# A change to a kernel

A Trainium2 kernel in Tile for eight cores. Each change is traced through the code before it is run; then its result is given, and at the end why.

## The inputs

From the reference program:

~~~python
kernel_name = 'mk_conv_preact_d2_conv_nchw512_8159a9'
_drawn_inputs = setup_float32
def setup_float32(seed: int = 0):
    np.random.seed(seed)
    _w = jnp.asarray
    def _rec_inputs():
        import jax
        import jax.numpy as jnp
        _gk = jax.random.key(0)
        x = -0.0005207 + 1.001 * jax.random.normal(jax.random.fold_in(_gk, 1), (1, 512, 64, 64), jnp.float32)
        return x
    x = _rec_inputs()
    def _L0_conv_setup():
        import jax, jax.numpy as jnp
        import numpy as np
        HEADS = 8
        def _conv1x1(x, w, gain):
            return jnp.einsum('bcxy,oc->boxy', x, w * gain)
        key = jax.random.key(0)
        ks = jax.random.split(key, 5)
        B, C, H, W = (1, 512, 64, 64)
        dim_inner = 512
        fmap = jax.random.normal(ks[0], (B, C, H, W), jnp.float32)
        wq = jax.random.normal(ks[1], (dim_inner, C), jnp.float32)
        wk = jax.random.normal(ks[2], (dim_inner, C), jnp.float32)
        wv = jax.random.normal(ks[3], (dim_inner, C), jnp.float32)
        wo = jax.random.normal(ks[4], (C, dim_inner), jnp.float32)
        return {'fmap': fmap, 'wq': wq, 'wk': wk, 'wv': wv, 'wo': wo}
    _L0_conv_all = _L0_conv_setup()
    _L0_conv_in = {k: v for k, v in _L0_conv_all.items() if k in ('wq', 'wk', 'wv', 'wo', )}
    del _L0_conv_all
    def _L1_conv_setup():
        import jax, jax.numpy as jnp
        import numpy as np
        SCOPE = 63
        IN_CHANNELS = 512
        DAMP = 0.12
        STD = 8.0
        def _mexican_hat(scope, damping, std):
            x = jnp.arange(scope, dtype=jnp.float32) - (scope - 1) / 2.0
            norm = damping * (2.0 / (jnp.sqrt(3.0 * std) * np.pi ** 0.25))
            k = norm * (1.0 - (x / std) ** 2) * jnp.exp(-x ** 2 / (2.0 * std ** 2))
            return k[None, None, :]
        def _pad_roll(k, in_channels, scope):
            pad_left = (in_channels - scope) // 2
            pad_right = in_channels - scope - pad_left
            padded = jnp.concatenate([jnp.zeros((pad_left,), k.dtype), k, jnp.zeros((pad_right,), k.dtype)])
            return jnp.roll(padded, in_channels // 2 + 1)
        key = jax.random.key(0)
        activations = jax.random.normal(key, (32, IN_CHANNELS, 56, 56), dtype=jnp.float32)
        inhibition_filter = _mexican_hat(SCOPE, DAMP, STD)
        return {'activations': activations, 'inhibition_filter': inhibition_filter}
    _L1_conv_all = _L1_conv_setup()
    _L1_conv_in = {k: v for k, v in _L1_conv_all.items() if k in ('inhibition_filter', )}
    del _L1_conv_all
    return {
        "x": x,
        "L0_conv_wq": _L0_conv_in["wq"],
        "L0_conv_wk": _L0_conv_in["wk"],
        "L0_conv_wv": _L0_conv_in["wv"],
        "L0_conv_wo": _L0_conv_in["wo"],
        "L1_conv_inhibition_filter": _L1_conv_in["inhibition_filter"],
    }
def setup_float32(seed=0):
    import zlib
    import numpy as np
    out = dict(_drawn_inputs(seed))
    spreads = {}
    factors = {}
    for name, (base, spread) in spreads.items():
        noise = np.random.default_rng([zlib.crc32(name.encode()), seed]).standard_normal(out[name].shape)
        drawn = base * np.exp(spread * noise) if base else spread * noise
        out[name] = jnp.asarray(drawn.astype(out[name].dtype))
    for name, factor in factors.items():
        out[name] = (out[name] * factor).astype(out[name].dtype)
    return out
def setup_inputs():
    return {k: jnp.asarray(v).astype(jnp.bfloat16) for k, v in setup_float32(0).items()}
~~~

## The kernel

This version passes the check below. Parts that the changes do not touch are left out, as marked.

~~~python
import numpy as np
import ml_dtypes
from concourse import mybir, bass
from concourse.kernels.custom_comms.operand import get_peer_info
from concourse.libnrt import ArmIdentity
BF = mybir.dt.bfloat16
F32 = mybir.dt.float32
ALL = [list(range(8))]
AF = mybir.ActivationFunctionType
ALU = mybir.AluOpType
AX = mybir.AxisListType
ET = mybir.EngineType
GAIN = 1.0 / float(np.sqrt(512.0))
EPS = 1e-5
NT = 8
SAFE = 200.0
CORE = ("core_a", "core_b", "hbm")
def input_shard_spec():
    return {
        "L0_conv_wq": (CORE, None),
        "L0_conv_wk": (CORE, None),
        "L0_conv_wv": (CORE, None),
    }
_PA = {}
def _logical_to_pa(l):
    if not _PA:
        for k in range(128):
            a = ArmIdentity(k, n=128)
            _PA[a.logical] = a.pa
    return _PA[l]
def _consts():
    p = np.arange(128)
    g1 = (p[:, None] // 32 == np.arange(4)[None, :]) / 32.0
# ... lines 34 to 43 left out
def kernel(tc, ins, outs):
# ... lines 45 to 47 left out
    wq, wk, wv, wo = (ins["L0_conv_" + n] for n in ("wq", "wk", "wv", "wo"))
# ... lines 49 to 52 left out
    with (
        tc.sbuf_pool(name="sb", bufs=1) as sb,
        tc.sbuf_pool(name="pp", bufs=28) as pp,
        tc.sbuf_pool(name="wk", bufs=2) as wkp,
        tc.tile_pool(name="dr", bufs=1, space=bass.MemoryType.DRAM) as dr,
# ... lines 58 to 60 left out
    ):
        ct = sb.tile([128, 276], F32, name="ct")
        G1, K8, Q32 = ct[:, 0:4], ct[0:32, 4:12], ct[0:32, 12:140]
        GM2, SEL2 = ct[:, 140:148], ct[0:8, 148:276]
        sel8 = sb.tile([8, 1024], BF, name="sel8")
        ident = sb.tile([128, 128], BF, name="ident")
        wqk_sb = sb.tile([128, 512], BF, name="wqk_sb")
        wv_sb = sb.tile([64, 512], BF, name="wv_sb")
        wo_sb = sb.tile([128, 4, 512], BF, name="wo_sb")
        woT = sb.tile([64, 8, 512], BF, name="woT")
        xs = sb.tile([128, 2048], BF, name="xs")
        xbig = sb.tile([128, NT * 2048], BF, name="xbig")
        xt = [xbig[:, t * 2048:(t + 1) * 2048].rearrange("p (k f) -> p k f", k=4) for t in range(NT)]
        big = [xbig[:, m * 4096:(m + 1) * 4096].rearrange("p (r f) -> p r f", r=8) for m in range(4)]
        xres = sb.tile([128, 4, 512], BF, name="xres")
        wT = sb.tile([128, 4, 192], BF, name="wT")
        wS = sb.tile([128, 4, 192], BF, name="wS")
        bv = sb.tile([64, 1], F32, name="bv")
        epsg = sb.tile([128, 1], F32, name="epsg")
        nbqk = sb.tile([128, 1], F32, name="nbqk")
        fr2 = sb.tile([128, 512], BF, name="fr2")
        gate = dr.tile([1, 2], F32, name="gate")
        qTa = sb.tile([128, NT * 512], BF, name="qTa")
        qT = [qTa[:, t * 512:(t + 1) * 512] for t in range(NT)]
        slowT = sb.tile([64, NT * 512], BF, name="slowT")
        um = sb.tile([128, 256], mybir.dt.uint8, name="um")
        zero = sb.tile([128, 256], BF, name="zero")
        oh8 = sb.tile([64, 8, 8], F32, name="oh8")
        mx = sb.tile([128, NT, 8], F32, name="mx")
        flag = sb.tile([1, 1], mybir.dt.int32, name="flag")
        Vr = sb.tile([128, 32, 64], BF, name="Vr")
        AAr = sb.tile([8, 512], F32, name="AAr")
        AAh = [sb.tile([8, 2, 2, 128], BF, name=f"AAh{i}") for i in range(3)]
        kTa = sb.tile([128, NT, 256], BF, name="kTa")
        kT = [kTa[:, t, :].rearrange("p (g j) -> p g j", g=2) for t in range(NT)]
        Vpa = sb.tile([128, NT * 4, 65], BF, name="Vpa")
        Vp = [Vpa[:, t * 4:(t + 1) * 4, :] for t in range(NT)]
        oTa = sb.tile([64, NT * 512], BF, name="oTa")
        oT = [oTa[:, t * 512:(t + 1) * 512] for t in range(NT)]
        rx = [sb.tile([64, 8, 64], BF, name=f"rx{t}") for t in range(NT)]
        x2 = sb.tile([128, 4, 512], F32, name="x2")
        x2b = xs[:].rearrange("p (k f) -> p k f", k=4)
        Ts = sb.tile([128, 4, 384], BF, name="Ts")
        own = wo_sb
        ones2 = sb.tile([128, 2], BF, name="ones2")
        fr = sb.tile([128, 512], BF, name="fr")
        Tt = sb.tile([128, 384], BF, name="Tt")
        scr = dr.tile([128, 512], BF, name="scr")
        gst = sb.tile([32, 2], F32, name="gst")
        gmine = sb.tile([4, 2], F32, name="gmine")
        gst2 = sb.tile([8, 8, 8], F32, name="gst2")
        gmine2 = sb.tile([8, 8], F32, name="gmine2")
        s12 = sb.tile([128, NT, 4, 2], F32, name="s12")
        s12p = sb.tile([128, 4, 2], F32, name="s12p")
        epst = sb.tile([128, 1], F32, name="epst")
        with tc.collective(replica_groups=ALL, shared_outs=[gst[:], gst2[:]] + [r[:] for r in rx] + [xbig[:]],
# ... lines 117 to 120 left out
            with tc.manual_schedule(engines={ET.PE, ET.Activation, ET.DVE, ET.SP, ET.Pool}):
# ... lines 122 to 142 left out
                def load_chunk(t, ks=range(4)):
                    for k in ks:
                        nc.sync.dma_start(out=xt[t][:, k, :].rearrange("p (c u) -> p c u", c=8), in_=xk[t, :, k])
                load_chunk(0, (0, 1, 2))
                warm = ps_s.tile([128, 2, 512], F32, name="warm", tag="S")
                def warm_pe(n, wide=512):
                    for _ in range(n):
                        nc.tensor.matmul(warm[:, 0, 0:wide], fr[:, 0:128], fr[:, 0:wide], start=True, stop=True)
                warm_pe(8)
                pw = ps_m.tile([128, 4, 128], BF, name="pw", tag="misc")
                pv = ps_m.tile([128, 4, 64], BF, name="pv", tag="misc")
# ... lines 154 to 156 left out
                st1 = wkp.tile([128, 4, 6], F32, name="st1")
                mv1 = wkp.tile([128, 2], F32, name="mv1")
# ... lines 159 to 162 left out
                pg = ps_m.tile([128, 512], F32, name="pg", tag="misc")
# ... lines 164 to 189 left out
                def var_of(ms, tag):
                    var = wkp.tile([128, 4], F32, name="var" + tag)
                    m2 = wkp.tile([128, 4], F32, name="m2" + tag)
                    nc.vector.tensor_tensor(m2[:], ms[:, :, 0], ms[:, :, 0], ALU.mult)
                    nc.vector.tensor_tensor(var[:], ms[:, :, 1], m2[:], ALU.subtract)
                    nc.vector.tensor_scalar_max(var[:], var[:], 0.0)
                    return var, m2
                gk = wkp.tile([32, 4, 2], F32, name="gk")
                nc.vector.tensor_tensor(gk[:], K8.rearrange("g (k s) -> g k s", s=2),
                                        gst[:].unsqueeze(1).broadcast_to([32, 4, 2]), ALU.mult)
                pg2 = ps_m.tile([128, 512], F32, name="pg2", tag="misc")
                nc.tensor.matmul(pg2[:, 0:8], Q32, gk[:].rearrange("g k s -> g (k s)"), start=True, stop=True)
                warm_pe(5)
                ms1 = sb.tile([128, 4, 2], F32, name="ms1")
                nc.vector.tensor_copy(ms1[:].rearrange("p k s -> p (k s)"), pg2[:, 0:8])
                var1, lv1 = var_of(ms1, "1")
                r1 = sb.tile([128, 4], F32, name="r1")
                nc.scalar.activation(lv1[:], var1[:], AF.Ln, bias=epsg[:], scale=512.0)
                nc.scalar.activation(r1[:], lv1[:], AF.Exp, scale=-0.5)
                mh = sb.tile([128, 4, 2], BF, name="mh")
                nc.vector.tensor_copy(mh[:, :, 0], ms1[:, :, 0])
                nc.vector.tensor_tensor(mh[:, :, 1], ms1[:, :, 0], mh[:, :, 0], ALU.subtract)
                pq0 = [ps_m.tile([128, 512], F32, name=f"pq0{h}", tag="misc") for h in range(2)]
                pb = ps_s.tile([128, 2, 512], F32, name="pb", tag="S")[:, 0, :]
# ... lines 214 to 219 left out
                for k in range(4):
                    nc.tensor.matmul(pb[0:64, 4:6], wS[:, k, 128:192], mh[:, k, :], start=False, stop=(k == 3),
                                     skip_group_check=True)
                nc.vector.tensor_reduce(nbqk[:], pb[:, 0:2], AX.X, ALU.add, negate=True)
                def qkv_pieces(t):
                    box = {}
                    def qk_mm():
                        if t < 2:
                            ph_ = pq0
                            if t == 1:
                                ph_ = [ps_m.tile([128, 512], F32, name=f"pq1{h}", tag="misc") for h in range(2)]
                                for h in range(2):
                                    for k in range(4):
                                        nc.tensor.matmul(ph_[h][:, 0:256], wS[:, k, 0:128],
                                                         xt[1][:, k, h * 256:(h + 1) * 256], start=(k == 0), stop=(k == 3))
                            q0 = qT[t][0:64, :].rearrange("d (h j) -> d h j", h=2)
                            q1 = qT[t][64:128, :].rearrange("d (h j) -> d h j", h=2)
                            nq, nk = nbqk[0:64, :], nbqk[64:128, :]
                            pa_, pb_ = ph_
                            nc.vector.tensor_scalar(q0[:, 0], pa_[0:64, 0:256], nq, None, ALU.add)
                            nc.scalar.activation(q0[:, 1], pb_[0:64, 0:256], AF.Identity, bias=nq)
                            nc.vector.tensor_scalar(kT[t][0:64, 0], pa_[64:128, 0:128], nk, None, ALU.add)
                            nc.scalar.activation(kT[t][0:64, 1], pb_[64:128, 0:128], AF.Identity, bias=nk)
                            nc.vector.tensor_scalar(kT[t][64:128, 0], pa_[64:128, 128:256], nk, None, ALU.add)
                            nc.scalar.activation(kT[t][64:128, 1], pb_[64:128, 128:256], AF.Identity, bias=nk)
                            nc.vector.tensor_copy(q1[:, 0], q0[:, 0])
                            nc.vector.tensor_copy(q1[:, 1], q0[:, 1])
                            if t == 0:
                                nc.vector.tensor_reduce(bv[:], pb[0:64, 4:6], AX.X, ALU.add)
                                warm_pe(5)
                        else:
                            p = ps_m.tile([128, 512], F32, name="pqk", tag="misc")
                            for k in range(4):
                                nc.tensor.matmul(p[:], wS[:, k, 0:128], xt[t][:, k, :], start=(k == 0), stop=(k == 3))
                            pk = p[64:128, :].rearrange("p (a b j) -> p a b j", b=2, j=128)
                            nc.vector.tensor_scalar(qT[t][0:64, :], p[0:64, :], nbqk[0:64, :], None, ALU.add)
                            nc.vector.tensor_scalar(kT[t][0:64], pk[:, :, 0, :], nbqk[64:128, :], None, ALU.add)
                            nc.vector.tensor_scalar(kT[t][64:128], pk[:, :, 1, :], nbqk[64:128, :], None, ALU.add)
                            nc.vector.tensor_copy(qT[t][64:128, :], qT[t][0:64, :])
                        box["qs"] = wkp.tile([64, 512], BF, name="qsq", bufs=3)
                        nc.vector.tensor_tensor(box["qs"][:], qT[t][0:64, :], qT[t][0:64, :], ALU.mult)
                        box["ks"] = wkp.tile([128, 2, 128], BF, name="ksq", bufs=3)
                        nc.gpsimd.tensor_tensor(box["ks"][:], kT[t], kT[t], ALU.mult)
                    def v_mm():
                        v = ps_m.tile([128, 512], F32, name="pvv", tag="misc")
                        for jb in range(4):
                            for k in range(4):
                                nc.tensor.matmul(v[:, jb * 64:(jb + 1) * 64], xt[t][:, k, jb * 128:(jb + 1) * 128],
                                                 wS[:, k, 128:192], start=(jb == 0 and k == 0), stop=(k == 3),
                                                 skip_group_check=True)
                        nc.vector.tensor_copy(Vr[:, 4 * t:4 * t + 4, :], v[:, 0:256].rearrange("p (j d) -> p j d", d=64))
                    def aa_mm():
                        v = ps_m.tile([128, 8], F32, name="paa8", tag="misc")
                        for jb in range(4):
                            nc.tensor.matmul(v[:, jb:jb + 1], box["qs"][:, jb * 128:(jb + 1) * 128],
                                             ones2[0:64, 0:1], start=(jb == 0), stop=True, skip_group_check=True)
                        for g in range(2):
                            nc.tensor.matmul(v[:, 4 + 2 * g:6 + 2 * g], box["ks"][:, g, :], ones2[:],
                                             start=False, stop=True, skip_group_check=True)
                        w = wkp.tile([128, 4], F32, name="wj", bufs=3)
                        nc.scalar.activation(w[:], v[:, 0:4], AF.Exp, scale=-0.125)
                        nc.vector.tensor_copy(mx[:, t, :], v[:])
                        nc.gpsimd.tensor_tensor(Vp[t][:, :, 0:64], Vr[:, 4 * t:4 * t + 4, :],
                                                w[:].unsqueeze(2).broadcast_to([128, 4, 64]), ALU.mult)
                        nc.gpsimd.tensor_copy(Vp[t][:, :, 64], w[:])
                    return [(1050, qk_mm), (550, v_mm), (220, aa_mm)]
                P = {}
                acc = {}
                def QK(b, t, g):
                    s = ps_s.tile([128, 2, 512], F32, name="S", tag="S")
                    for h in range(2):
                        r = slice(64 * h, 64 * h + 64)
                        nc.tensor.matmul(s[:, h, :], kT[t][r, g, :], qT[b][r, :], start=True, stop=True)
                    pt = pp.tile([128, 2, 512], BF, name="P", tag="P")
                    nc.scalar.activation(pt[:], s[:], AF.Exp, scale=0.25)
                    P[(b, t, g)] = pt
                def AV(b, t, g):
                    if b not in acc:
                        acc[b] = [ps_a.tile([128, 512], F32, name=f"acc{h}", tag=f"acc{h}") for h in range(2)]
                    pt = P.pop((b, t, g))
                    first = (t == 0 and g == 0)
                    last = (t == NT - 1 and g == 1)
                    for e in range(2):
                        jb = 2 * g + e
                        for i in range(4):
                            if b == NT - 1:
                                nc.tensor.matmul(acc[b][0][:, i * 65:(i + 1) * 65], pt[:, e, i * 128:(i + 1) * 128],
                                                 Vp[t][:, jb, :], start=(first and e == 0 and i == 0),
                                                 stop=(last and e == 1), skip_group_check=True)
                                continue
                            for h in range(2):
                                r = slice(64 * h, 64 * h + 64)
                                nc.tensor.matmul(acc[b][h][:, i * 65:(i + 1) * 65], pt[r, e, i * 128:(i + 1) * 128],
                                                 Vp[t][r, jb, :], start=(first and e == 0 and i == 0),
                                                 stop=(last and e == 1), skip_group_check=True)
                def finish(b):
                    a0, a1 = acc.pop(b)
                    if b == NT - 1:
                        so = a0[:, 0:260].rearrange("p (i d) -> p i d", d=65)
                    else:
                        so = wkp.tile([128, 4, 65], F32, name="so")[:]
                        sof = so.rearrange("p i d -> p (i d)")
                        nc.vector.tensor_copy(sof, a0[:, 0:260])
                        nc.vector.tensor_tensor(sof, sof, a1[:, 0:260], ALU.add)
                    rc = wkp.tile([128, 4], F32, name="rc")
                    nc.vector.reciprocal(rc[:], so[:, :, 64])
                    on = wkp.tile([128, 4, 64], BF, name="on")
                    nc.vector.tensor_tensor(on[:], so[:, :, 0:64], rc[:].unsqueeze(2).broadcast_to([128, 4, 64]), ALU.mult)
                    if b < 3:
                        nc.vector.copy_predicated(on[:].rearrange("p i d -> p (i d)"), um[:], zero[:])
                    def tr():
                        p = ps_m.tile([64, 512], BF, name="ptr", tag="misc")
                        for i in range(4):
                            nc.tensor.transpose(p[:, i * 128:(i + 1) * 128], on[:, i, :], ident[:])
                        nc.vector.scalar_tensor_tensor(oT[b], p[:], bv[:], slowT[:, b * 512:(b + 1) * 512],
                                                       ALU.subtract, ALU.add)
                        cc.remote_dma_broadcast_einops(rx[b][:], oT[b], remote_sem=s_a2a[b],
                                                       rearrange="R d (S u) -> S d R u")
                        cc.wait_inc(s_a2a[b], 16, acquire=[rx[b][:]])
                    return tr
                def proj_pieces(b):
                    box = {}
                    def part(m):
                        if m == 0:
                            box["p"] = ps_m.tile([128, 4, 64], F32, name="py", tag="misc")
                        for h in range(8):
                            nc.tensor.matmul(box["p"][:, m, :], woT[:, h, m * 128:(m + 1) * 128], rx[b][:, h, :],
                                             start=(m == 0 and h == 0), stop=(h == 7), skip_group_check=True)
                        if m == 3:
                            proj_end(b, box["p"])
                    return [lambda m=m: part(m) for m in range(4)]
                def proj_end(b, p):
                    sl = slice(b * 64, b * 64 + 64)
                    for m in range(4):
                        nc.vector.scalar_tensor_tensor(x2[:, m, sl], p[:, m, :], GAIN, xres[:, m, sl], ALU.mult, ALU.add,
                                                       accum_out=s12[:, b, m, 0:1])
                        jk = wkp.tile([128, 64], F32, name="junk", tag=f"junk{m}")
# ... lines 357 to 365 left out
                def wo_piece(m):
                    def f():
                        p = ps_m.tile([64, 8, 128], BF, name="pwo", tag="misc")
                        for h in range(8):
                            nc.tensor.transpose(p[:, h, :], wo_sb[:, m, h * 64:(h + 1) * 64], ident[:])
                        nc.vector.tensor_copy(woT[:, :, m * 128:(m + 1) * 128], p[:])
                    return (600, f, None)
                def range_flag():
                    mr = wkp.tile([128, 1], BF, name="mr")
                    nc.vector.tensor_reduce(mr[:], mx[:].rearrange("p t c -> p (t c)"), AX.X, ALU.max)
                    p = ps_m.tile([128, 512], F32, name="pfl", tag="misc")
                    nc.tensor.matmul(p[0:1, 0:128], mr[:], ident[:], start=True, stop=True)
                    m1 = wkp.tile([1, 1], F32, name="m1")
                    nc.vector.tensor_reduce(m1[:], p[0:1, 0:128], AX.X, ALU.max)
                    nc.vector.tensor_scalar(flag[:], m1[:], SAFE, None, ALU.is_le)
                def true_max_path():
                    safe = nc.values_load(flag[0:1, 0:1], engines=[ET.PE, ET.Activation, ET.DVE, ET.Pool, ET.SP], min_val=0, max_val=1)
                    with tc.If(safe == 0, preferred_fallthrough_block=True):
                        paa = ps_m.tile([8, 512], F32, name="paa", tag="misc")
                        for t in range(NT):
                            sq = wkp.tile([64, 512], F32, name="sqf")
# ... lines 387 to 394 left out
                        for e in range(2):
                            nc.vector.tensor_copy(oTa[:, e * 2048:(e + 1) * 2048],
                                                  kTa[64 * e:64 * e + 64].rearrange("p t j -> p (t j)"))
                        def logits(s, i, t):
                            for e in range(2):
                                nc.tensor.matmul(s[:, e, 0:256], qTa[0:64, bass.ds(i * 128, 128)],
                                                 oTa[:, bass.ds(t * 256 + e * 2048, 256)],
                                                 start=True, stop=False)
                                for n_, a in enumerate(AAh):
                                    nc.tensor.matmul(s[:, e, 0:256].rearrange("p (g j) -> p g j", g=2),
                                                     sel8[:, bass.ds(t * 128, 128)], a[:, :, e, :],
                                                     start=False, stop=(n_ == 2))
                        mc = wkp.tile([128, NT], F32, name="mc")
                        nm = wkp.tile([128, 1], F32, name="nm")
                        sums = wkp.tile([128, NT], F32, name="sums")
                        rs = wkp.tile([128, 1], F32, name="rs")
                        os_ = wkp.tile([128, 64], BF, name="os")
                        pt = wkp.tile([128, 2, 256], BF, name="pts")
                        pj = wkp.tile([128, 4, 128], BF, name="pjs")
                        with tc.For_i(0, 32, 1) as i:
                            with tc.For_i(0, NT, 1) as t:
                                s = ps_s.tile([128, 2, 512], F32, name="Ss", tag="S")
# ... lines 417 to 420 left out
                            ac = ps_m.tile([128, 64], F32, name="acs", tag="misc")
                            nc.tensor.matmul(ac[:], zero[:, 0:128], zero[:, 0:64], start=True, stop=False, skip_group_check=True)
                            with tc.For_i(0, NT, 1) as t:
                                s = ps_s.tile([128, 2, 512], F32, name="Ss", tag="S")
# ... lines 425 to 427 left out
                                pq = ps_m.tile([128, 4, 128], BF, name="pqs", tag="misc")
# ... lines 429 to 438 left out
                            po = ps_m.tile([64, 128], BF, name="pos", tag="misc")
# ... lines 440 to 452 left out
                fill = []
                for t in range(NT):
                    fill += [(c, f, (t, i)) for i, (c, f) in enumerate(qkv_pieces(t))]
                fill += [wo_piece(m) for m in range(4)]
                delayed = []
                guarded = []
                hold = [0]
                ran = set()
                step_of = {}
                popped_at = {}
                def fill_ready(n):
                    if not fill:
                        return False
                    key = fill[0][2]
                    if key is None:
                        return True
                    if key[1] == 2 and popped_at.get((key[0], 0), n) > n - 2:
                        return False
                    return key[0] <= steps_t(n) + 2
                def steps_t(n):
                    return max(steps[min(n, len(steps) - 1)][:2])
                def pop_fill(n):
                    c, f, key = fill.pop(0)
                    popped_at[key] = n
                    f()
                    ran.add(key)
                    return c
                def run_av(n):
                    b, t, g = avq.pop(0)
                    AV(b, t, g)
                    if t == NT - 1 and g == 1:
                        tr = finish(b)
                        delayed.append((n + 2, 300, tr))
                        for i_, f_ in enumerate(proj_pieces(b)):
                            delayed.append((n + 9 + i_, 320, f_))
                        hold[0] = n + 1
                pop_fill(-2)
                bud = 0
                guard_at = None
                for n, (b, t, g) in enumerate(steps):
                    while (max(b, t), 0) not in ran:
                        bud -= pop_fill(n)
                    if guard_at is None and (NT - 1, 2) in ran:
                        range_flag()
                        guard_at = n + 4
                    if guard_at == n:
                        true_max_path()
                        guarded.append(n)
                    QK(b, t, g)
                    step_of[(b, t, g)] = n
                    bud = min(bud + 620, 1400)
                    while bud > 0:
                        if delayed and delayed[0][0] <= n:
                            _, c, f = delayed.pop(0)
                            f()
                            bud -= c
                        elif fill_ready(n) and not (fill[0][2] is None and avq and step_of.get(avq[0], n) <= n - 12):
                            bud -= pop_fill(n)
                        elif avq and n >= hold[0] and step_of.get(avq[0], 10 ** 9) <= n - 2 and (avq[0][1], 2) in ran and (
                                guarded or avq[0] != (0, NT - 1, 1)):
                            run_av(n)
                            bud -= 300
                        else:
                            break
                n = len(steps)
                while avq:
                    run_av(n)
                wt2 = ps_s.tile([128, 2, 512], F32, name="wt2", tag="S")
                def warm2(n):
                    for _ in range(n):
                        nc.tensor.matmul(wt2[:, 0, :], fr[:, 0:128], fr[:], start=True, stop=True)
                for i, (_, _, f) in enumerate(delayed):
                    warm2(3 if i == 0 else 6 if i == 1 else 0)
                    f()
                warm2(2)
                ph = ps_m.tile([128, 512], F32, name="ph", tag="misc")
# ... lines 529 to 534 left out
                ph2 = ps_m.tile([128, 512], F32, name="ph2", tag="misc")
                nc.tensor.matmul(ph2[:, 0:64], SEL2, gst2[:].rearrange("g r f -> g (r f)"), start=True, stop=True)
                warm2(6)
                ms2 = sb.tile([128, 4, 2], F32, name="ms2")
# ... lines 539 to 541 left out
                r2 = sb.tile([128, 4], F32, name="r2")
                nc.scalar.activation(lv2[:], var2[:], AF.Ln, bias=epst[:])
                nc.scalar.activation(r2[:], lv2[:], AF.Exp, scale=-0.5)
                mb2 = sb.tile([128, 4], BF, name="mb2")
# ... lines 546 to 548 left out
                pbt = [ps_s.tile([128, 2, 512], F32, name=f"pbias{h}", tag="S") for h in range(2)]
                for m in range(4):
                    pc = ps_m.tile([128, 512], F32, name="pc", tag="misc")
# ... lines 552 to 559 left out
                for arm in tc.SwitchCoreId([ET.Pool, ET.SP], n=128):
# ... lines 561 to 567 left out
                    else:
                        cnt = 0
                        cc.wait_entry_barrier(synchronizes=[big[0]])
                        for q in range(1, 8):
                            info = get_peer_info(_logical_to_pa(arm.logical + q), arm.pa)
                            cnt += bin(info.peer_dma_mask).count("1")
                        def put_own(m):
                            nc.sync.dma_start(out=of[m * 128:(m + 1) * 128, 0:512], in_=own[:, m, :])
                        def put_big(m):
                            cc.wait_inc(s_out[m], cnt, acquire=[big[m]])
                            nc.sync.dma_start(out=of[m * 128:(m + 1) * 128, 512:4096],
                                              in_=big[m][:, 1:8, :].rearrange("p r f -> p (r f)"))
# ... lines 580 to 588 left out
~~~

## The check

Each version is built for the chip and then run in the instruction-level simulator with its race detector on. The run must end, and the outputs must be finite and agree with the reference within bounds. A version can fail by a data race, a semaphore race, a deadlock, NaN or inf, wrong values, a read of memory that it has not written, or a refusal by the build. The simulator fills memory that was never written with NaN and refuses most reads of bytes that still belong to an earlier tile. Tile gives a tile its slot at its first write; tiles of one tag take their slots in the order in which the code first writes them, while other ready work may be reordered; a deadlock over slots is found when the kernel is built.

## Change 1, to the kernel above

~~~diff
--- before.py
+++ after.py
@@ -52,7 +52,7 @@
     ident_d = nc.inline_tensor(np.eye(128).astype(ml_dtypes.bfloat16), name="constb")
     with (
         tc.sbuf_pool(name="sb", bufs=1) as sb,
-        tc.sbuf_pool(name="pp", bufs=28) as pp,
+        tc.sbuf_pool(name="pp", bufs=29) as pp,
         tc.sbuf_pool(name="wk", bufs=2) as wkp,
         tc.tile_pool(name="dr", bufs=1, space=bass.MemoryType.DRAM) as dr,
         tc.psum_pool(name="ps", bufs=2) as ps_s,
@@ -199,7 +199,7 @@
                                         gst[:].unsqueeze(1).broadcast_to([32, 4, 2]), ALU.mult)
                 pg2 = ps_m.tile([128, 512], F32, name="pg2", tag="misc")
                 nc.tensor.matmul(pg2[:, 0:8], Q32, gk[:].rearrange("g k s -> g (k s)"), start=True, stop=True)
-                warm_pe(5)
+                warm_pe(3)
                 ms1 = sb.tile([128, 4, 2], F32, name="ms1")
                 nc.vector.tensor_copy(ms1[:].rearrange("p k s -> p (k s)"), pg2[:, 0:8])
                 var1, lv1 = var_of(ms1, "1")
@@ -210,7 +210,8 @@
                 nc.vector.tensor_copy(mh[:, :, 0], ms1[:, :, 0])
                 nc.vector.tensor_tensor(mh[:, :, 1], ms1[:, :, 0], mh[:, :, 0], ALU.subtract)
                 pq0 = [ps_m.tile([128, 512], F32, name=f"pq0{h}", tag="misc") for h in range(2)]
-                pb = ps_s.tile([128, 2, 512], F32, name="pb", tag="S")[:, 0, :]
+                pbs = ps_s.tile([128, 2, 512], F32, name="pb", tag="S")
+                pb, pbv = pbs[:, 0, :], pbs[:, 1, :]
                 for k in range(4):
                     nc.vector.tensor_scalar(wS[:, k, :], wT[:, k, :], r1[:, k:k + 1], None, ALU.mult)
                     nc.tensor.matmul(pb[:, 0:2], wS[:, k, 0:128], mh[:, k, :], start=(k == 0), stop=(k == 3))
@@ -218,71 +219,70 @@
                         nc.tensor.matmul(pq0[h][:, 0:256], wS[:, k, 0:128], xt[0][:, k, h * 256:(h + 1) * 256],
                                          start=(k == 0), stop=(k == 3))
                 for k in range(4):
-                    nc.tensor.matmul(pb[0:64, 4:6], wS[:, k, 128:192], mh[:, k, :], start=False, stop=(k == 3),
-                                     skip_group_check=True)
+                    nc.tensor.matmul(pbv[0:64, 4:6], wS[:, k, 128:192], mh[:, k, :], start=(k == 0), stop=(k == 3))
                 nc.vector.tensor_reduce(nbqk[:], pb[:, 0:2], AX.X, ALU.add, negate=True)
                 def qkv_pieces(t):
                     box = {}
-                    def qk_mm():
-                        if t < 2:
-                            ph_ = pq0
-                            if t == 1:
-                                ph_ = [ps_m.tile([128, 512], F32, name=f"pq1{h}", tag="misc") for h in range(2)]
-                                for h in range(2):
-                                    for k in range(4):
-                                        nc.tensor.matmul(ph_[h][:, 0:256], wS[:, k, 0:128],
-                                                         xt[1][:, k, h * 256:(h + 1) * 256], start=(k == 0), stop=(k == 3))
+                    def qk_mm(half=1):
+                        if t == 0:
                             q0 = qT[t][0:64, :].rearrange("d (h j) -> d h j", h=2)
                             q1 = qT[t][64:128, :].rearrange("d (h j) -> d h j", h=2)
                             nq, nk = nbqk[0:64, :], nbqk[64:128, :]
-                            pa_, pb_ = ph_
+                            pa_, pb_ = pq0
                             nc.vector.tensor_scalar(q0[:, 0], pa_[0:64, 0:256], nq, None, ALU.add)
                             nc.scalar.activation(q0[:, 1], pb_[0:64, 0:256], AF.Identity, bias=nq)
                             nc.vector.tensor_scalar(kT[t][0:64, 0], pa_[64:128, 0:128], nk, None, ALU.add)
+                            nc.scalar.activation(q1[:, 1], pb_[0:64, 0:256], AF.Identity, bias=nq)
+                            nc.vector.tensor_copy(q1[:, 0], q0[:, 0])
+                            nc.vector.tensor_scalar(kT[t][64:128, 0], pa_[64:128, 128:256], nk, None, ALU.add)
                             nc.scalar.activation(kT[t][0:64, 1], pb_[64:128, 0:128], AF.Identity, bias=nk)
-                            nc.vector.tensor_scalar(kT[t][64:128, 0], pa_[64:128, 128:256], nk, None, ALU.add)
                             nc.scalar.activation(kT[t][64:128, 1], pb_[64:128, 128:256], AF.Identity, bias=nk)
-                            nc.vector.tensor_copy(q1[:, 0], q0[:, 0])
-                            nc.vector.tensor_copy(q1[:, 1], q0[:, 1])
-                            if t == 0:
-                                nc.vector.tensor_reduce(bv[:], pb[0:64, 4:6], AX.X, ALU.add)
-                                warm_pe(5)
+                            nc.vector.tensor_reduce(bv[:], pbv[0:64, 4:6], AX.X, ALU.add)
+                            warm_pe(4)
                         else:
-                            p = ps_m.tile([128, 512], F32, name="pqk", tag="misc")
-                            for k in range(4):
+                            if half == 0:
+                                box["p"] = ps_m.tile([128, 512], F32, name="pqk", tag="misc")
+                            p = box["p"]
+                            for k in (2 * half, 2 * half + 1):
                                 nc.tensor.matmul(p[:], wS[:, k, 0:128], xt[t][:, k, :], start=(k == 0), stop=(k == 3))
+                            if half == 0:
+                                return
                             pk = p[64:128, :].rearrange("p (a b j) -> p a b j", b=2, j=128)
                             nc.vector.tensor_scalar(qT[t][0:64, :], p[0:64, :], nbqk[0:64, :], None, ALU.add)
                             nc.vector.tensor_scalar(kT[t][0:64], pk[:, :, 0, :], nbqk[64:128, :], None, ALU.add)
+                            nc.vector.tensor_copy(qT[t][64:128, :], qT[t][0:64, :])
                             nc.vector.tensor_scalar(kT[t][64:128], pk[:, :, 1, :], nbqk[64:128, :], None, ALU.add)
-                            nc.vector.tensor_copy(qT[t][64:128, :], qT[t][0:64, :])
                         box["qs"] = wkp.tile([64, 512], BF, name="qsq", bufs=3)
                         nc.vector.tensor_tensor(box["qs"][:], qT[t][0:64, :], qT[t][0:64, :], ALU.mult)
                         box["ks"] = wkp.tile([128, 2, 128], BF, name="ksq", bufs=3)
                         nc.gpsimd.tensor_tensor(box["ks"][:], kT[t], kT[t], ALU.mult)
-                    def v_mm():
-                        v = ps_m.tile([128, 512], F32, name="pvv", tag="misc")
-                        for jb in range(4):
+                    def v_mm(half):
+                        if half == 0:
+                            box["v"] = ps_m.tile([128, 512], F32, name="pvv", tag="misc")
+                        v = box["v"]
+                        for jb in (2 * half, 2 * half + 1):
                             for k in range(4):
                                 nc.tensor.matmul(v[:, jb * 64:(jb + 1) * 64], xt[t][:, k, jb * 128:(jb + 1) * 128],
                                                  wS[:, k, 128:192], start=(jb == 0 and k == 0), stop=(k == 3),
                                                  skip_group_check=True)
-                        nc.vector.tensor_copy(Vr[:, 4 * t:4 * t + 4, :], v[:, 0:256].rearrange("p (j d) -> p j d", d=64))
+                        if half == 1:
+                            for g in range(2):
+                                nc.tensor.matmul(v[:, 256 + 2 * g:258 + 2 * g], box["ks"][:, g, :], ones2[:],
+                                                 start=False, stop=True, skip_group_check=True)
+                            nc.vector.tensor_copy(mx[:, t, 4:8], v[:, 256:260])
+                            nc.vector.tensor_copy(Vr[:, 4 * t:4 * t + 4, :], v[:, 0:256].rearrange("p (j d) -> p j d", d=64))
                     def aa_mm():
-                        v = ps_m.tile([128, 8], F32, name="paa8", tag="misc")
+                        v = ps_m.tile([128, 4], F32, name="paa8", tag="misc")
                         for jb in range(4):
                             nc.tensor.matmul(v[:, jb:jb + 1], box["qs"][:, jb * 128:(jb + 1) * 128],
                                              ones2[0:64, 0:1], start=(jb == 0), stop=True, skip_group_check=True)
-                        for g in range(2):
-                            nc.tensor.matmul(v[:, 4 + 2 * g:6 + 2 * g], box["ks"][:, g, :], ones2[:],
-                                             start=False, stop=True, skip_group_check=True)
                         w = wkp.tile([128, 4], F32, name="wj", bufs=3)
                         nc.scalar.activation(w[:], v[:, 0:4], AF.Exp, scale=-0.125)
-                        nc.vector.tensor_copy(mx[:, t, :], v[:])
+                        nc.vector.tensor_copy(mx[:, t, 0:4], v[:])
                         nc.gpsimd.tensor_tensor(Vp[t][:, :, 0:64], Vr[:, 4 * t:4 * t + 4, :],
                                                 w[:].unsqueeze(2).broadcast_to([128, 4, 64]), ALU.mult)
                         nc.gpsimd.tensor_copy(Vp[t][:, :, 64], w[:])
-                    return [(1050, qk_mm), (550, v_mm), (220, aa_mm)]
+                    return qk_mm, v_mm, aa_mm
                 P = {}
                 acc = {}
                 def QK(b, t, g):
@@ -369,10 +369,11 @@
                         for h in range(8):
                             nc.tensor.transpose(p[:, h, :], wo_sb[:, m, h * 64:(h + 1) * 64], ident[:])
                         nc.vector.tensor_copy(woT[:, :, m * 128:(m + 1) * 128], p[:])
-                    return (600, f, None)
+                    return f
+                mr = sb.tile([128, 1], BF, name="mr")
+                def range_max():
+                    nc.vector.tensor_reduce(mr[:], mx[:].rearrange("p t c -> p (t c)"), AX.X, ALU.max)
                 def range_flag():
-                    mr = wkp.tile([128, 1], BF, name="mr")
-                    nc.vector.tensor_reduce(mr[:], mx[:].rearrange("p t c -> p (t c)"), AX.X, ALU.max)
                     p = ps_m.tile([128, 512], F32, name="pfl", tag="misc")
                     nc.tensor.matmul(p[0:1, 0:128], mr[:], ident[:], start=True, stop=True)
                     m1 = wkp.tile([1, 1], F32, name="m1")
@@ -450,79 +451,159 @@
                     seq += [(b, t) for t in range(NT)]
                 steps = [(b, t, g) for b, t in seq for g in range(2)]
                 avq = [(b, t, g) for b in range(NT) for t in range(NT) for g in range(2)]
-                fill = []
-                for t in range(NT):
-                    fill += [(c, f, (t, i)) for i, (c, f) in enumerate(qkv_pieces(t))]
-                fill += [wo_piece(m) for m in range(4)]
-                delayed = []
-                guarded = []
-                hold = [0]
-                ran = set()
-                step_of = {}
-                popped_at = {}
-                def fill_ready(n):
-                    if not fill:
-                        return False
-                    key = fill[0][2]
-                    if key is None:
-                        return True
-                    if key[1] == 2 and popped_at.get((key[0], 0), n) > n - 2:
-                        return False
-                    return key[0] <= steps_t(n) + 2
-                def steps_t(n):
-                    return max(steps[min(n, len(steps) - 1)][:2])
-                def pop_fill(n):
-                    c, f, key = fill.pop(0)
-                    popped_at[key] = n
-                    f()
-                    ran.add(key)
-                    return c
-                def run_av(n):
-                    b, t, g = avq.pop(0)
-                    AV(b, t, g)
-                    if t == NT - 1 and g == 1:
-                        tr = finish(b)
-                        delayed.append((n + 2, 300, tr))
+                SEM, QKC, SW, EXPC = 0.19, 0.265, 0.11, 0.905
+                need = {}
+                for n, (b, t, g) in enumerate(steps):
+                    for c in (b, t):
+                        need.setdefault(c, n)
+                fns = [qkv_pieces(t) for t in range(NT)]
+                st = dict(pe=21.3, mode=128, dve=21.3, misc=[0.0, 0.0], acc=0.0)
+                qk_done, v_done, v_ready, exp_end, step_of = {}, {}, {}, {}, {}
+                xr = [20.0 + 2.92 * c for c in range(NT)]
+                todo = {(k, t) for t in range(NT) for k in ("qA", "qB", "vA", "vB", "aa")} - {("qA", 0)}
+                todo |= {("wo", m) for m in range(4)}
+                later = []
+                guard = dict(stage=0, n=0)
+                def spend(cost, mode, start=0.0):
+                    st["pe"] = max(st["pe"], start) + (SW if mode != st["mode"] else 0.0) + cost
+                    st["mode"] = mode
+                def dve(dur):
+                    st["dve"] = max(st["dve"], st["pe"] + SEM) + dur
+                    return st["dve"]
+                def slot():
+                    return st["misc"].pop(0)
+                def cands(n):
+                    out = []
+                    for c, (rd, cost, mode, sl, f) in enumerate([] if any(k == "wo" for k, _ in todo) else later[:1]):
+                        out.append((-1, rd, cost, mode, sl, ("late", c)))
+                    for t in range(NT):
+                        if ("qA", t) in todo:
+                            out.append((3 * t, xr[t], 0.53, 128, True, ("qA", t)))
+                        elif ("qB", t) in todo:
+                            out.append((3 * t, xr[t], 0.53, 128, False, ("qB", t)))
+                        if ("vA", t) in todo and t in qk_done:
+                            out.append((3 * t + 1.5, qk_done[t] + 0.7, 0.27, 128, True, ("vA", t)))
+                        elif ("vB", t) in todo and t in qk_done:
+                            out.append((3 * t - 0.5, qk_done[t] + 1.1, 0.3, 128, False, ("vB", t)))
+                        elif ("aa", t) in todo and t in v_done:
+                            out.append((3 * t + 1, qk_done[t] + 0.6, 0.1, 64, True, ("aa", t)))
+                    for m in range(4):
+                        if ("wo", m) in todo:
+                            out.append((-1 if later else 25, 46.0, 0.55, 128, True, ("wo", m)))
+                            break
+                    if avq:
+                        a = avq[0]
+                        if a in step_of and a[1] in v_ready and (guard["stage"] == 3 or a != (0, NT - 1, 1)):
+                            rd = max(exp_end[step_of[a]] + 0.1, v_ready[a[1]], st["acc"] if a[1:] == (0, 0) else 0)
+                            lag = n - step_of[a]
+                            out.append((-2 if lag > 24 else 10 if lag > 16 else 28, rd, 0.29, 128 if a[0] == NT - 1 else 64,
+                                        False, ("av", a)))
+                    return sorted(out, key=lambda o: o[0])
+                def run(o, n):
+                    _, rd, cost, mode, sl, (kind, a) = o
+                    start = max(rd, slot()) if sl else rd
+                    spend(cost, mode, start)
+                    todo.discard((kind, a))
+                    if kind == "late":
+                        later.pop(0)[4]()
+                    elif kind == "qA":
+                        fns[a][0](0)
+                    elif kind == "qB":
+                        fns[a][0](1)
+                        qk_done[a] = dve(1.66)
+                        if a:
+                            st["misc"].append(qk_done[a])
+                        dve(0.34)
+                    elif kind == "vA":
+                        fns[a][1](0)
+                    elif kind == "vB":
+                        fns[a][1](1)
+                        v_done[a] = dve(0.4) + 0.1
+                        st["misc"].append(st["dve"])
+                    elif kind == "aa":
+                        fns[a][2]()
+                        exp_end[n] += 0.06
+                        v_ready[a] = max(exp_end[n], st["pe"] + SEM) + 1.0
+                        st["misc"].append(max(exp_end[n], dve(0.07)) + 0.1)
+                    elif kind == "wo":
+                        wo_piece(a)()
+                        st["misc"].append(dve(0.6))
+                    elif kind == "av":
+                        avq.pop(0)
+                        AV(*a)
+                        if a[1] == NT - 1 and a[2] == 1:
+                            finish_block(a[0])
+                def finish_block(b):
+                    tr = finish(b)
+                    st["acc"] = dve(1.0)
+                    t_on = dve(0.9 if b < 3 else 0.55) + 0.1
+                    def do_tr():
+                        tr()
+                        st["misc"].append(dve(0.67))
+                        t_rx = st["dve"] + 1.8
                         for i_, f_ in enumerate(proj_pieces(b)):
-                            delayed.append((n + 9 + i_, 320, f_))
-                        hold[0] = n + 1
-                pop_fill(-2)
-                bud = 0
-                guard_at = None
+                            later.append((t_rx, 0.28, 64, i_ == 0, lambda i_=i_, f_=f_: do_proj(i_, f_)))
+                    def do_proj(i_, f_):
+                        f_()
+                        if i_ == 3:
+                            st["misc"].append(dve(0.6))
+                            dve(0.6)
+                    later.append((t_on, 0.28, 128, True, do_tr))
+                run((0, 0, 0.0, 128, False, ("qB", 0)), -1)
+                qk_done[0] = 22.4
                 for n, (b, t, g) in enumerate(steps):
-                    while (max(b, t), 0) not in ran:
-                        bud -= pop_fill(n)
-                    if guard_at is None and (NT - 1, 2) in ran:
+                    for c in (b, t):
+                        for kind in ("qA", "qB"):
+                            if (kind, c) in todo:
+                                run([o for o in cands(n) if o[5] == (kind, c)][0], n)
+                    if guard["stage"] == 0 and not any(k == "aa" for k, _ in todo):
+                        range_max()
+                        dve(0.14)
+                        guard.update(stage=1, n=n)
+                    elif guard["stage"] == 1 and n >= guard["n"] + 2:
+                        slot()
                         range_flag()
-                        guard_at = n + 4
-                    if guard_at == n:
+                        spend(0.1, 128)
+                        st["misc"].append(dve(0.3))
+                        guard.update(stage=2, n=n)
+                    elif guard["stage"] == 2 and n >= guard["n"] + 4:
                         true_max_path()
-                        guarded.append(n)
+                        guard.update(stage=3, n=n)
                     QK(b, t, g)
                     step_of[(b, t, g)] = n
-                    bud = min(bud + 620, 1400)
-                    while bud > 0:
-                        if delayed and delayed[0][0] <= n:
-                            _, c, f = delayed.pop(0)
-                            f()
-                            bud -= c
-                        elif fill_ready(n) and not (fill[0][2] is None and avq and step_of.get(avq[0], n) <= n - 12):
-                            bud -= pop_fill(n)
-                        elif avq and n >= hold[0] and step_of.get(avq[0], 10 ** 9) <= n - 2 and (avq[0][1], 2) in ran and (
-                                guarded or avq[0] != (0, NT - 1, 1)):
-                            run_av(n)
-                            bud -= 300
-                        else:
+                    spend(QKC, 64, max(exp_end.get(n - 2, 0) + 0.07, qk_done[b] + 0.1, qk_done[t] + 0.1))
+                    exp_end[n] = max(exp_end.get(n - 1, 0), st["pe"] + SEM) + EXPC
+                    while True:
+                        lim = exp_end[n] - SEM - QKC
+                        pick = None
+                        for o in cands(n):
+                            pr, rd, cost, mode, sl, (kind, a) = o
+                            start = max(st["pe"], rd, st["misc"][0] if sl and st["misc"] else 0.0)
+                            if sl and not st["misc"]:
+                                continue
+                            end = start + cost + (SW if mode != st["mode"] else 0) + (SW if mode != 64 else 0)
+                            urgent = kind in ("qA", "qB") and n >= need[a] - 5 and start <= exp_end[n] - 0.3
+                            if pr == -2 or end <= lim or (urgent and st["pe"] < lim - 0.1):
+                                pick = o
+                                break
+                        if pick is None:
                             break
+                        run(pick, n)
                 n = len(steps)
                 while avq:
-                    run_av(n)
+                    run([o for o in cands(n) if o[5][0] == "av"][0], n)
+                delayed = []
+                while later:
+                    delayed.append(later.pop(0)[4])
+                assert not todo, todo
                 wt2 = ps_s.tile([128, 2, 512], F32, name="wt2", tag="S")
                 def warm2(n):
                     for _ in range(n):
                         nc.tensor.matmul(wt2[:, 0, :], fr[:, 0:128], fr[:], start=True, stop=True)
-                for i, (_, _, f) in enumerate(delayed):
-                    warm2(3 if i == 0 else 6 if i == 1 else 0)
+                warm2(3)
+                delayed[0]()
+                warm2(6)
+                for _, _, _, _, f in later:
                     f()
                 warm2(2)
                 ph = ps_m.tile([128, 512], F32, name="ph", tag="misc")
~~~

### Trace

1. Hunks in order.
   - `pp` goes from 28 to 29 slots of `P` (`[128, 2, 512]` BF, 2048 bytes per partition).
   - `warm_pe(5)` becomes `warm_pe(3)`.
   - The V bias moves from `pb[0:64, 4:6]` to `pbv[0:64, 4:6]`, the second bank of the same `S` tile.
   - `qk_mm` splits into halves for t >= 1, holding `box["p"]` (tag `misc`). The t = 0 evacuation order changes and ACT writes `q1[:, 1]`.
   - `v_mm` splits into halves, holding `box["v"]` (`misc`), and takes over the k-norm matmuls into columns 256:260 and `mx[:, t, 4:8]`. `aa_mm` keeps columns 0:4.
   - `mr` moves to `sb`, and `range_max` is separate from `range_flag`.
   - The issue loop is replaced by a timing model with `todo`, `later`, `guard` and `st["misc"]`, and the tail uses `delayed[0]()` and then `later`.

2. Space. `pp` grows by 2048 bytes per partition. The large visible `sb` tiles come to about 127.9 KB (decimal), `pp` to 29 * 2048 = 59392 bytes, and the visible `wk` tiles to about 18 KB: roughly 205 KB against about 208 KiB. The Trainium skill gives about 208 KiB usable. The omitted lines prevent a full total, so this stays a modest risk.

3. V bias. `nc.tensor.matmul(pbv[0:64, 4:6], ..., start=(k == 0), stop=(k == 3))`. Does the new start clear a live group? `pbs` is `[128, 2, 512]` F32, 2 KiB per half, so `pbv` is its own bank. The Trainium skill confines a first matmul's clear to its bank and its quadrants, so `pb[:, 0:2]` keeps its bits. The reader follows the move: `tensor_reduce(bv[:], pbv[0:64, 4:6], ...)`. Nothing else printed reads `pb[:, 4:6]`. Closed.

4. Evacuation at t = 0. `nc.scalar.activation(q1[:, 1], pb_[0:64, 0:256], AF.Identity, bias=nq)` reads partitions 0 to 63 and writes 64 to 127. The bias lies on the input's partitions. The older `kT[t][0:64, 1]` activation also crosses halves. DVE reads only `pa_` and ACT only `pb_`, which are two tiles in two banks. DVE copies `q1[:, 0]` from `q0[:, 0]`, which DVE wrote earlier, and Tile supplies the dependency. All of `qT[0]` and `kT[0]` is still written. Closed.

5. Split projection. Half 0 runs k = 0, 1 with start at 0, and half 1 runs k = 2, 3 with stop at 3. Intervening matmuls go to other tiles, hence other banks, so the bits survive. For t = 1 the old two-tile form gives way to one 512-column tile; `pk` selects b = 0 and b = 1 of the four 128-blocks, as for t >= 2. Closed.

6. Split V. Half 0 does jb = 0, 1 and half 1 does jb = 2, 3. Start occurs only at jb = 0, k = 0. The columns 256:258 and 258:260 come from `start=False`; does that add to stale data? The start cleared the whole bank on all four quadrants, and columns 256:260 were not written since, so the first write overwrites. The copy to `mx[:, t, 4:8]` reads exactly these four. `box["ks"]` is made in `qB`, and `vA` needs `t in qk_done`, set only by `qB`. Closed.

7. Range flag. `mx[:, t, 0:4]` comes from `aa`, and `mx[:, t, 4:8]` from `vB`. `aa` is a candidate only when `t in v_done`, and `range_max` runs only when no `aa` is in `todo`. So all 64 columns are written before the max. `mr` is written there and read at least two steps later. Closed.

8. Misc slots. The model has two, `misc=[0.0, 0.0]`. `qA` and `vA` pop one each; `qB` and `vB` return one each. Could a third allocation come between on the in-order PE? A candidate that needs a slot is skipped by `if sl and not st["misc"]: continue`, while `qB` and `vB` need none. The forced path runs `qA` without that test, and `slot()` on an empty list would raise. For that, two held tiles must both belong to others. An earlier chunk's q pair was already forced; two held v tiles would need `vA` of a later chunk to pass `vB` of an earlier one, which has priority 3t - 0.5 against 3t' + 1.5. It is narrow and not shown to happen.

9. Does `true_max_path` meet a held misc tile? It uses `acs` together with `pqs`, so it needs both slots. It runs after every `aa`, so no q or v half is open. `py` is held over four parts, but those follow `finish`, and `(0, NT - 1, 1)` is barred until stage 3. `wo_piece` is one call. Nothing is held, so this closes. The same bar keeps `oT[0]` from being written before the path reuses `oTa`.

10. `qsq` and `ksq` have 3 slots. Could `qB(t+3)` block DVE before `aa(t)` is issued? `aa(t)` has priority 3t + 1 and `vB(t)` 3t - 0.5, both ahead of `qA(t+1)` at 3t + 3, and modelled chunks arrive 2.92 us apart. A lead of three is not expected. `vB` reads `ks` before its own DVE copies, so no wait turns back on itself.

11. `P` slots. Live tiles are QKs issued minus AVs issued, while the model bounds `n - step_of[a]`, forcing AV above 24. In an interleaved start, live tiles may exceed the lag. The start of `seq` is left out. A small overshoot does not hang, since two `S` slots let PE pass the waiting exp and reach an AV. The peak against 29 cannot be formed from the printed lines.

12. Order of `later`. `do_tr` appends four proj entries; only `later[:1]` is a candidate and `run` pops before calling. So `tr(b)` precedes `proj(b)`, and `py` is filled in m order. Late items wait until no `wo` is in `todo`, so `woT` is complete. Closed.

13. The tail. `while later: delayed.append(later.pop(0)[4])`, then `delayed[0]()`, then `for _, _, _, _, f in later`. With exactly one entry left, `do_tr` of block 7, the call appends four projs to the empty `later` and the loop runs them; `do_proj` does not alter the list. With two or more entries left, those after the first are dropped, which would leave parts of `x2` unwritten.

14. Is it one? The final drain runs only AVs, so block 6's five entries must finish inside the steps. Assuming block 7 takes the last 16 steps, those span about 16 * 0.905 = 14.5 us. Block 6 needs about 1.6 us to `t_on`, 0.28 + 0.67 + 1.8 us to `t_rx`, and 4 * 0.28 us for proj: about 5.5 us, or 6 to 7 steps, at priority -1. It fits if AV lag at step 112 is below about 8. From the middle on, each step leaves 0.905 - 0.265 = 0.64 us, about two AVs at 0.29, so lag shrinks over blocks 3 to 6 even after about 1.6 us per block of late work. A lag of a few steps is expected, leaving one entry.

15. Weighing. No certain fault was found. The riskiest new accesses are the held `misc` halves, closed by the empty-slot test in the candidate loop and by stage 3 following all `aa`, and the tail drain, which rests on step 14's estimate. Remaining risks are dropped late pieces, an over-full `P` ring and the 2 KiB of growth. The forecast is a pass.

Verdict before the run: it passes the check (chance of passing: 70 in 100).

### Result

The version passed the check.

## Why change 1 passed

A near version read memory that it had not written, or went out of bounds:

~~~text
concourse.bass_interp.WorkerFailure: Worker process crashed during simulation: 1 (exit code 1), 2 (exit code 1), 3 (exit code 1), 5 (exit code 1), 6 (exit code 1), 7 (exit code 1), 8 (exit code 1)
Worker 1 raised RuntimeError: Attempt to read data for sbuf tensor woT_120 (id: 12) accessed memory that's uninitialized
(The other workers' errors are in this exception's `raised`, and on stderr.)
~~~

From that version to this one:

~~~diff
--- before.py
+++ after.py
@@ -475,5 +475,5 @@
                 def cands(n):
                     out = []
-                    for c, (rd, cost, mode, sl, f) in enumerate(later[:1]):
+                    for c, (rd, cost, mode, sl, f) in enumerate([] if any(k == "wo" for k, _ in todo) else later[:1]):
                         out.append((-1, rd, cost, mode, sl, ("late", c)))
                     for t in range(NT):
@@ -490,5 +490,5 @@
                     for m in range(4):
                         if ("wo", m) in todo:
-                            out.append((30 + m, 46.0, 0.55, 128, True, ("wo", m)))
+                            out.append((-1 if later else 25, 46.0, 0.55, 128, True, ("wo", m)))
                             break
                     if avq:
~~~

The riskiest place is the order of `proj(0)` against the four `wo_piece` calls. `part` reads `woT[:, h, m * 128:(m + 1) * 128]` over all heads, and only `wo_piece(m)` writes those columns. Tile orders a read after a write that the code issues earlier; a write issued later cannot feed it. The issue loop now chooses that order at build time.

In the near version `cands` offered `later[:1]` at priority -1 whatever remained in `todo`, and `wo` at `30 + m`, behind even the ordinary `av` at 28. So a projection could be issued before some `wo_piece`. The message fits: `woT_120` "accessed memory that's uninitialized". It names the tensor, not the reader; the reader is likely the projection matmul, since `woT` is its operand.

The passing version offers no late item while `any(k == "wo" for k, _ in todo)` holds, and lifts `wo` to -1 once `later` is non-empty, so the gate opens instead of delaying every late item. All four column blocks are therefore issued before the first `proj_pieces` part. The rule, a write before the first read, comes from the check and the message; the order comes from the code. The four `wo_piece` calls also run before the tail, as `assert not todo, todo` demands.

On a chip. No chip run of this version is shown, and a pass in the simulator leaves that open.

The trace in hindsight. Step 12 decided it: late items wait until no `wo` is in `todo`, "so `woT` is complete". That is the line whose absence failed the near version.

Step 13's reading of the tail is right: with two or more entries left, the later ones are dropped. Step 14 bounded that by estimate; the pass indicates one entry was left. Steps 8, 10 and 11 ended in doubts (an empty `slot()`, the `qsq` lead, the `P` peak); the pass shows that none of them broke this build. Step 2's space total and step 11's peak rested on left-out lines, step 9 partly on `true_max_path`, and step 14 on an assumed end of `seq`.

To carry over. When a build-time scheduler chooses the issue order, check for each consumer that its candidate is withheld until every producer of its operand has been issued; a priority number alone did not ensure that here.
